# A change to a kernel

A Trainium2 kernel in raw Bass. Each change is traced through the code before it is run; then its result is given, and at the end why.

## The kernel

This version passes the check below. Parts that the changes do not touch are left out, as marked.

~~~python
from contextlib import ExitStack
import numpy as np
import concourse.bass as bass
from concourse import mybir
P = 128
BATCH, SEQ, D = 4, 256, 512
TOK = BATCH * SEQ
HALF = 512
NH = TOK // HALF
KT = D // P
SLOTS = 4
HEADS, HD = 32, 16
# ... lines 13 to 22 left out
GRP2 = 4
LORA = 2.0
RANK = 16
# ... lines 26 to 42 left out
def constants():
    c = np.zeros((P, C_WIDTH), np.float32)
    c[:, C_ID:C_ID + P] = np.eye(P)
    c[:, C_MEAN:C_MEAN + P] = 1.0 / D
# ... lines 47 to 60 left out
    ang = np.outer(np.arange(SEQ, dtype=np.float32), freq).astype(np.float32)
    half = ang[:, np.arange(P) % (HD // 2)].T
    pair = ang[:, (np.arange(P) % HD) // 2].T
    c[:, C_COS0:C_COS0 + SEQ], c[:, C_SIN0:C_SIN0 + SEQ] = np.cos(half), np.sin(half)
    c[:, C_COS1:C_COS1 + SEQ], c[:, C_SIN1:C_SIN1 + SEQ] = np.cos(pair), np.sin(pair)
# ... lines 66 to 69 left out
class Signal:
    def __init__(self, sem):
        self.sem = sem
        self.count = 1
    def reserve(self, n):
        base = self.count
        self.count += n
        return base
class Stage:
    pass
def build(nc, t, out):
    ctx = ExitStack()
    with ctx:
        def sb(name, shape, dt=F32):
            return ctx.enter_context(nc.sbuf_tensor(name, shape, dt))
        signals = []
        def sig(name):
            signals.append(Signal(ctx.enter_context(nc.semaphore(name))))
            return signals[-1]
# ... lines 89 to 98 left out
        b2s = sb("b2s", [P, SLOTS])
        wscale = sb("wscale", [P, 2, F3 // P, KT])
        wscale2 = sb("wscale2", [P, KT, F3 // P])
        xT = sb("xT", [P, KT, TOK])
        xn_hi = sb("xn_hi", [P, KT, TOK], F32R)
        xn_lo = sb("xn_lo", [P, KT, TOK], F32R)
        nat = sb("nat", [P, SLOTS, D])
        w_hi = sb("w_hi", [P, SLOTS, D], F32R)
        w_lo = sb("w_lo", [P, SLOTS, D], F32R)
        arena_at = nc.sbuf_base
        def arena(*tensors):
            with ExitStack() as own:
                made = [own.enter_context(nc.sbuf_tensor(n, s, *(dt or [F32]))) for n, s, *dt in tensors]
            assert nc.sbuf_base == arena_at
            return made
        F11, F14 = -(-F0 // P), F3 // P
        x_nat, = arena(("x_nat", [P, TOK // P, D]))
        cen, sq, inv = arena(("cen", [P, KT, TOK]), ("sq", [P, KT, TOK]), ("inv", [P, TOK]))
        ROWS_DOWN = slice(64, 64 + GROUPS_DOWN)
        h0_hi, h0_lo, sgf0, hot, hot_d, packed, zero, scale, deq = arena(
            ("h0_hi", [P, F11, TOK], F32R), ("h0_lo", [P, F11, TOK], F32R), ("sgf0", [P, 2, NH, HALF]),
            ("hot", [P, F0]), ("hot_d", [P, F0]), ("packed", [P, F0 // PACK], I32),
# ... lines 121 to 129 stand in the diff
            ("at_q", [P, QC, TOK]), ("at_k", [P, QC, TOK]), ("at_v", [P, QC, TOK]),
            ("at_val", [P, TOK // P, QC, HPC, VW]), ("at_km", [P, 2, HPC, SEQ]), ("at_qs", [P, QC, SEQ]),
            ("at_p", [P, 3, 512]), ("at_pt", [P, 2, 512]), ("at_on", [P, 2, 2, P]),
            ("at_lo", [P, QC, TOK], F32R), ("at_small", [P, 64]))
        at_q2, at_k2, at_hi = arena(
# ... lines 135 to 143 stand in the diff
            ("small2", [P, 4, 8]))
        bank = [ctx.enter_context(nc.psum_tensor(f"bank{i}", [P, 512], F32)) for i in range(8)]
        turn_bank = [bank[0], bank[1]]
        acc = [[bank[2], bank[3]], [bank[4], bank[5]]]
        qk_dram = nc.dram_tensor("qk_scratch", (H2, 2, P, TOK), F32).ap()
# ... lines 149 to 155 left out
        loaded = [sig(f"loaded{j}") for j in range(SLOTS)]
# ... lines 157 to 176 left out
        s_ready = sig("s_ready")
# ... lines 178 to 188 left out
        stored = [sig(f"stored{j}") for j in range(SLOTS)]
        norm_done = sig("norm_done")
        v_ready = sig("v_ready")
        v_copied = sig("v_copied")
        small = sig("small")
# ... lines 194 to 208 stand in the diff
        def loop(eng, n, body):
            if n > 2:
                with eng.Fori(0, n) as it:
                    body(it)
# ... lines 213 to 215 left out
        STAGES = ["start", "norm0", "up0", "down0", "in0", "prep0", "att0", "wo0",
                  "norm1", "up1", "down1", "in1", "prep1", "att1", "wo1",
# ... lines 218 to 222 left out
        def join(sp, stage):
            sp.wait_ge(phase, 4 * (STAGES.index(stage) + 1))
# ... lines 225 to 228 left out
        def at(half):
            return slice(half * HALF, (half + 1) * HALF)
        def plan_chunks(n, mode, per_slot):
            s = Stage()
            s.n, s.mode = n, mode
            s.lo0, s.hi0, s.used0 = lo.reserve(n), hi.reserve(n), used.reserve(n)
            s.turned0 = turned.reserve(n if mode != "direct" else 0)
            s.scaled0 = scaled.reserve(n if mode == "scaled" else 0)
            m = n if mode == "dequant" else 0
            s.un0, s.cen0, s.deq0 = unpacked.reserve(m), centred.reserve(m), dequant.reserve(m)
            dmas = per_slot if isinstance(per_slot, list) else [per_slot] * n
            s.dmas = dmas
            s.load0 = [loaded[j].reserve(16 * sum(dmas[j::SLOTS])) for j in range(SLOTS)]
            return s
        def loaded_count(s, i, j):
            if isinstance(i, int):
                return s.load0[j] + 16 * sum(s.dmas[j:i + 1:SLOTS])
            return s.load0[j] + 4 * s.dmas[j] * (i - j) + 16 * s.dmas[j]
        def before(i, n):
            return max(i - n + 1, 0) if isinstance(i, int) else i - n + 1
        def sp_slot(sp, s, i):
            if isinstance(i, int) and i < SLOTS or s.mode == "direct":
                sp.wait_ge(lo.sem, s.lo0 + before(i, SLOTS))
            elif s.mode == "dequant":
                sp.wait_ge(centred.sem, s.cen0 + before(i, SLOTS))
            else:
                sp.wait_ge(turned.sem, s.turned0 + before(i, SLOTS))
        def pool_scale(pool, s, i, j, w, factors):
            pool.wait_ge(loaded[j].sem, loaded_count(s, i, j))
            v = nat[:, j, 0:w].rearrange("p (k c) -> p k c", c=P)
            nc.gpsimd.tensor_tensor(v, v, tail_bcast(factors, P), ALU.mult).then_inc(scaled.sem, 1)
        def pe_turn(pe, s, i, j, views):
# ... lines 261 to 265 left out
            for k, v in enumerate(views):
                rows, width = v.shape[0], v.free_size()
                mm = nc.tensor.transpose(turn_bank[j % 2][0:width, k * P:k * P + rows], v, ident[0:rows, 0:rows])
            mm.then_inc(turned.sem, 1)
        def pe_spread(pe, s, i, j, g, hots, first, kts, cols):
            pe.wait_ge(dequant.sem, s.deq0 + before(i, 2))
            for k, (kt, rows) in enumerate(kts):
                for b, table in ((turn_bank[j % 2], zero), (bank[6 + j % 2], scale)):
                    n = cols.stop - cols.start if isinstance(cols, slice) else P
                    mm = nc.tensor.matmul(b[0:rows, k * P:k * P + n], hots[g, first + kt * P:first + kt * P + rows],
                                          table[g, cols], start=True, stop=True)
            mm.then_inc(turned.sem, 1)
        def dve_dequant(dve, s, i, j, parts):
            dve.wait_ge(loaded[j].sem, loaded_count(s, i, j))
            for n, (r, c) in enumerate(parts):
# ... lines 281 to 286 left out
            for r, c in parts:
                ins = nc.vector.tensor_tensor(deq[r, j % 2, c], nat[r, j, c].bitcast(I32),
                                              turn_bank[j % 2][r, c], ALU.subtract)
            ins.then_inc(centred.sem, 1)
            dve.wait_ge(centred.sem, s.cen0 + i + 1)
            for r, c in parts:
                ins = nc.vector.tensor_tensor(deq[r, j % 2, c], deq[r, j % 2, c],
                                              bank[6 + j % 2][r, c], ALU.mult)
# ... lines 295 to 301 left out
        def act_hi(act, s, i, j, parts):
            if s.mode == "direct":
                act.wait_ge(loaded[j].sem, loaded_count(s, i, j))
                act.wait_ge(used.sem, s.used0 + before(i, SLOTS))
# ... lines 306 to 310 left out
            for r, c in parts:
                ins = nc.scalar.activation(w_hi[r, j, c], src[r, c], ACT.Copy)
            ins.then_inc(hi.sem, 1)
        def dve_lo(dve, s, i, j, parts):
            dve.wait_ge(hi.sem, s.hi0 + i + 1)
            src = chunk_source(s, j)
            for r, c in parts:
                ins = nc.vector.tensor_tensor(w_lo[r, j, c], src[r, c], w_hi[r, j, c].bitcast(F32), ALU.subtract)
            ins.then_inc(lo.sem, 1)
        def pe_chunk(pe, s, i, j, rows, rhs, to, first=True, last=True, more=None):
            pe.wait_ge(lo.sem, s.lo0 + i + 1)
            for half in range(NH):
                for k, n in enumerate(rows):
                    r_hi, r_lo = rhs(k, half)
                    for x, (w, r) in enumerate(((w_hi, r_hi), (w_hi, r_lo), (w_lo, r_hi))):
                        mm = nc.tensor.matmul(to[half][:, :], w[0:n, j, k * P:(k + 1) * P], r,
                                              start=first and k == 0 and x == 0,
                                              stop=last and more is None and k == len(rows) - 1 and x == 2)
                if more is not None:
                    mm = nc.tensor.matmul(to[half][:, :], *more(half), start=False, stop=True)
                if last and half == 0:
                    mm.then_inc(half0.sem, 1)
            mm.then_inc(used.sem, 1)
# ... lines 334 to 382 left out
        def pe_start(pe, s):
            pe.wait_ge(cst_in.sem, cst_in.count)
            pe.wait_ge(x_in.sem, x_in.count)
            for k in range(KT):
                for half in range(NH):
# ... lines 388 to 390 left out
                    for j in range(4):
                        mm = nc.tensor.transpose(turn_bank[n % 2][:, j * P:(j + 1) * P],
                                                 x_nat[:, 4 * half + j, k * P:(k + 1) * P], ident)
                    mm.then_inc(step_a.sem, 1)
        def dve_start(dve, s):
# ... lines 396 to 404 left out
            for k in range(KT):
                for half in range(NH):
                    n = NH * k + half
                    dve.wait_ge(step_a.sem, s.a0 + n + 1)
                    nc.vector.tensor_copy(xT[:, k, at(half)], turn_bank[n % 2][:, :]).then_inc(out_read.sem, 1)
# ... lines 410 to 417 left out
        def pe_end(pe, s):
            for n in range(TOK // P):
                if n >= 2:
                    pe.wait_ge(out_read.sem, s.out0 + n - 1)
                for k in range(KT):
                    mm = nc.tensor.transpose(turn_bank[n % 2][:, k * P:(k + 1) * P],
                                             xT[:, k, n * P:(n + 1) * P], ident)
                mm.then_inc(step_a.sem, 1)
# ... lines 426 to 429 left out
        def sp_end(sp, s):
# ... lines 431 to 433 left out
            sp.wait_ge(io.sem, io.count + 16 * (TOK // P))
# ... lines 435 to 443 left out
        def pe_norm(pe, s):
            mean = cst[:, C_MEAN:C_MEAN + P]
            for half in range(NH):
                for k in range(KT):
                    mm = nc.tensor.matmul(acc[0][half][:, :], mean, xT[:, k, at(half)], start=k == 0, stop=k == KT - 1)
                mm.then_inc(step_a.sem, 1)
            for half in range(NH):
                pe.wait_ge(step_c.sem, s.c0 + half + 1)
                for k in range(KT):
                    mm = nc.tensor.matmul(acc[1][half][:, :], mean, sq[:, k, at(half)], start=k == 0, stop=k == KT - 1)
                mm.then_inc(step_a.sem, 1)
        def dve_norm(dve, s):
            for half in range(NH):
                dve.wait_ge(step_a.sem, s.a0 + half + 1)
                nc.vector.tensor_tensor(cen[:, :, at(half)], xT[:, :, at(half)], bcast(acc[0][half][:, :], KT),
                                        ALU.subtract).then_inc(step_b.sem, 1)
            for half in range(NH):
                dve.wait_ge(step_c.sem, s.c0 + 2 + half + 1)
                nc.vector.reciprocal(inv[:, at(half)], inv[:, at(half)]).then_inc(step_d.sem, 1)
                dve.wait_ge(step_d.sem, s.d0 + 2 * half + 1)
                nc.vector.tensor_tensor(cen[:, :, at(half)], cen[:, :, at(half)], bcast(inv[:, at(half)], KT),
                                        ALU.mult).then_inc(step_d.sem, 1)
        def act_norm(act, s):
            for half in range(NH):
                act.wait_ge(step_b.sem, s.b0 + half + 1)
                nc.scalar.activation(sq[:, :, at(half)], cen[:, :, at(half)], ACT.Square).then_inc(step_c.sem, 1)
# ... lines 470 to 473 left out
            for half in range(NH):
                act.wait_ge(step_d.sem, s.d0 + 2 * half + 2)
                nc.scalar.activation(xn_hi[:, :, at(half)], cen[:, :, at(half)], ACT.Copy).then_inc(step_e.sem, 1)
# ... lines 477 to 512 left out
        def sp_up(sp, s, opening=False):
# ... lines 514 to 545 left out
        def act_up(act, s, opening=False):
            def work(i, j, ft):
                for half in range(NH):
# ... lines 549 to 555 left out
                    else:
                        act.wait_ge(up_read.sem, s.up0 + 2 * ft + half + 1)
                        nc.scalar.activation(s.h[0][:, bass.ds(ft, 1), at(half)].rearrange("p o c -> p (o c)"),
                                             s.hf[:, half, :], ACT.Copy).then_inc(h_hi_done.sem, 1)
# ... lines 560 to 607 left out
        def sp_proj(sp, s, opening=False):
# ... lines 609 to 752 left out
        def pe_prep(pe, s):
# ... lines 754 to 759 left out
            for n in range(2 * s.n_v):
                if n >= 2:
                    pe.wait_ge(v_copied.sem, s.vc0 + n - 1)
                for j in range(4):
                    tt = 4 * (n % 2) + j
                    mm = nc.tensor.transpose(bank[2 + n % 2][:, j * P:(j + 1) * P],
                                             at_v[:, n // 2, tt * P:(tt + 1) * P], ident)
                mm.then_inc(v_ready.sem, 1)
        def seqs(ap):
            return ap.rearrange("p (b s) -> p b s", s=SEQ)
        def dve_prep(dve, s):
            for n, (x, c, half) in enumerate(s.tiles):
# ... lines 772 to 775 left out
                nc.vector.tensor_tensor(rot, seqs(turn_bank[n % 2][:, :]),
                                        bcast(cst[:, s.rope[1]:s.rope[1] + SEQ], 2), ALU.mult).then_inc(step_b.sem, 1)
# ... lines 778 to 794 left out
        STEPS = 6
# ... lines 796 to 807 left out
        def pe_att(pe, s):
            def body(b):
                def scores(n):
                    c, part = divmod(n, STEPS)
                    qt, h, nh = step_heads(part)
                    if n == 0:
                        pe.wait_ge(qs_made.sem, s.qs + b + 1)
# ... lines 815 to 822 left out
                    nc.tensor.matmul(o[:, :, qt * P:keys], ident16[:, :], bcast(mask16[:, :], nh), start=False, stop=True)\
                      .then_inc(s_ready.sem, 1)
                def turns(n):
# ... lines 826 to 828 left out
                    for j in range(4):
                        mm = nc.tensor.transpose(bank[3 + n % 2][:, j * P:(j + 1) * P],
                                                 at_p[:, n % 3, j * P:(j + 1) * P], ident)
                    mm.then_inc(pt_ready.sem, 1)
                def values(n):
                    c, part = divmod(n, STEPS)
                    qt, h, nh = step_heads(part)
# ... lines 836 to 839 left out
                    for x in range(nh):
                        for kb in range(qt + 1):
                            j = x * (qt + 1) + kb
                            v = at_val[:, bass.ds(2 * b + kb, 1), c if s.n_v > 1 else 0, h + x, :]
                            mm = nc.tensor.matmul(o[:, qt, h + x, :], at_pt[:, n % 2, j * P:(j + 1) * P],
                                                  v.rearrange("p o d -> p (o d)"), start=kb == 0, stop=kb == qt)
                    mm.then_inc(pv_done.sem, 1)
                def turn_out(c):
                    pe.wait_ge(o_normed.sem, s.on + QC * b + c + 1)
                    pe.wait_ge(ot_lo.sem, s.tl + QC * b + c)
                    for qt in range(2):
                        mm = nc.tensor.transpose(bank[7][:, qt * P:(qt + 1) * P], at_on[:, c % 2, qt, :], ident)
                    mm.then_inc(ot_ready.sem, 1)
# ... lines 853 to 865 left out
        def dve_att(dve, s):
            def body(b):
                def top(n):
                    qt, h, nh = step_heads(n % STEPS)
                    dve.wait_ge(s_ready.sem, s.sr + ALL_STEPS * b + n + 1)
# ... lines 871 to 873 left out
                def copy(n):
# ... lines 875 to 877 left out
                    nc.vector.tensor_copy(at_pt[:, n % 2, :], bank[3 + n % 2][:, :]).then_inc(pt_copied.sem, 1)
# ... lines 879 to 907 left out
        def act_att(act, s):
            def body(b):
# ... lines 910 to 913 left out
                for n in range(ALL_STEPS):
                    qt, h, nh = step_heads(n % STEPS)
# ... lines 916 to 919 left out
                    for x in range(nh):
                        ins = nc.scalar.activation(at_p[:, n % 3, x * w:(x + 1) * w], bank[n % 3][:, x * w:(x + 1) * w],
# ... lines 922 to 927 left out
        def pool_att(pool, s):
            def body(b):
                pool.wait_ge(s_ready.sem, s.sr + ALL_STEPS * b)
                nc.gpsimd.tensor_copy(at_qs[:, :, :], at_q[:, :, bass.ds(b * SEQ, SEQ)]).then_inc(qs_made.sem, 1)
                for c in range(s.n_k):
                    if c >= 2:
                        pool.wait_ge(s_ready.sem, s.sr + ALL_STEPS * b + STEPS * (c - 1))
                    nc.gpsimd.tensor_tensor(at_km[:, c % 2, :, :], bcast(at_k[:, c, bass.ds(b * SEQ, SEQ)], HPC),
                                            tail_bcast(cst[:, C_HEAD:C_HEAD + HPC], SEQ), ALU.mult)\
                      .then_inc(km_made.sem, 1)
            loop(pool, BATCH, body)
        def plan_qk2():
            s = plan_chunks(2 * H2, "direct", 1)
            n = 4 * H2
            s.half00, s.sq0, s.ssq0 = half0.reserve(2 * H2), sq_done.reserve(n), ssq_done.reserve(n + 1) + 1
            s.small0 = small.reserve(2 * H2)
            s.raw0 = [x.reserve(2 * H2) for x in raw_done]
            s.st0 = [x.reserve(16 * H2 // 2) for x in stored]
            s.rounds, s.tail = H2 // 2, 0
            return s
        def sp_qk2(sp, s, opening=False):
            def load(i, j, h):
                sp_slot(sp, s, i)
                w = t["L2_attn_W" + "qk"[j % 2]].rearrange("(k p) n -> p k n", p=P)
                sp.dma_start(nat[:, j, :].rearrange("p (k c) -> p k c", c=P), w[:, :, bass.ds(h * P, P)])\
                  .then_inc(loaded[j].sem, 16)
            def store(i, j, h):
                sp.wait_ge(raw_done[j % 2].sem, s.raw0[j % 2] + 2 * h + 2)
                sp.dma_start(qk_dram[bass.ds(h, 1), j % 2, :, :].rearrange("o p c -> (o p) c"), raw2[:, j, :])\
                  .then_inc(stored[j].sem, 16)
            up_rounds(sp, s, load, store, opening, LEAD_LOAD)
            for j in range(SLOTS) if not opening else ():
# ... lines 960 to 965 left out
        def act_qk2(act, s, opening=False):
            def work(i, j, h):
                for half in range(NH):
# ... lines 969 to 974 left out
                    nc.scalar.activation(sq2[:, j, at(half)], acc[j % 2][half][:, :], ACT.Square,
                                         bias=b2s[:, j:j + 1]).then_inc(sq_done.sem, 1)
            up_rounds(act, s, lambda i, j, h: act_hi(act, s, i, j, ALL), work, opening)
        def dve_qk2(dve, s, opening=False):
            def ahead(i, j, h):
                nc.vector.tensor_scalar(b2s[:, j:j + 1], cols2[:, j % 2, bass.ds(h, 1)], 0.0, None, ALU.add)\
                  .then_inc(small.sem, 1)
                dve_lo(dve, s, i, j, ALL)
            def work(i, j, h):
                for half in range(NH):
# ... lines 985 to 987 left out
                    nc.vector.tensor_scalar(raw2[:, j, at(half)], acc[j % 2][half][:, :],
                                            cols2[:, j % 2, bass.ds(h, 1)], cols2[:, 3 + j % 2, bass.ds(h, 1)],
                                            ALU.add, ALU.mult).then_inc(raw_done[j % 2].sem, 1)
            up_rounds(dve, s, ahead, work, opening)
        def pool_qk2(pool, s, opening=False):
            def work(i, j, h):
                for half in range(NH):
                    pool.wait_ge(sq_done.sem, s.sq0 + 2 * i + half + 1)
                    pool.wait_ge(ssq_done.sem, s.ssq0 + 2 * i + half)
                    v = ssq[:, j % 2, at(half)]
                    nc.gpsimd.tensor_tensor(v, v, sq2[:, j, at(half)], ALU.add).then_inc(ssq_done.sem, 1)
# ... lines 999 to 1001 left out
        def plan_rms():
            s = Stage()
            s.a0, s.b0, s.c0 = step_a.reserve(4), step_b.reserve(4), step_c.reserve(4)
            return s
        def pe_rms(pe, s):
            for n in range(2):
                for half in range(NH):
                    nc.tensor.matmul(acc[n][half][:, :], cst[:, C_MEAN2:C_MEAN2 + P], ssq[:, n, at(half)],
                                     start=True, stop=True).then_inc(step_a.sem, 1)
        def act_rms(act, s):
            for n in range(2):
                for half in range(NH):
                    act.wait_ge(step_a.sem, s.a0 + 2 * n + half + 1)
                    nc.scalar.activation(rms[:, n, at(half)], acc[n][half][:, :], ACT.Sqrt, bias=eps[:, 1:2])\
                      .then_inc(step_b.sem, 1)
        def dve_rms(dve, s):
            for m in range(KT):
                nc.vector.tensor_scalar(xT[:, m, :], xT[:, m, :], bo2[:, m:m + 1], None, ALU.add)
            for n in range(2):
                for half in range(NH):
                    dve.wait_ge(step_b.sem, s.b0 + 2 * n + half + 1)
                    v = rms[:, n, at(half)]
                    nc.vector.reciprocal(v, v).then_inc(step_c.sem, 1)
            dve.wait_ge(step_c.sem, s.c0 + 2)
            nc.vector.tensor_scalar(rms[:, 0, :], rms[:, 0, :], float(1.0 / np.sqrt(HD2)), None, ALU.mult)
        GSTEPS = GRP2 * BATCH
        HSTEPS = GSTEPS // NH
        GROUPS2 = H2 // GRP2
        WO_SPLIT = (5, 9, 11, 13)
        def plan_att2():
            s = plan_chunks(GROUPS2 * KT, "direct", 1)
            used.count -= GROUPS2 * KT
            n = GROUPS2 * GSTEPS
            s.n = n
            s.sr, s.mx, s.ex, s.nd, s.pr, s.pc, s.pv, s.sm, s.oh, s.ol = (x.reserve(n) for x in (
# ... lines 1037 to 1044 stand in the diff
            s.wd, s.out0 = wo_done.reserve(s.o), out_read.reserve(s.o)
            s.wi = [x.reserve(16 * GROUPS2) for x in wo_in]
            s.wh, s.wl = (x.reserve(GROUPS2 * KT) for x in (wo_hi_done, wo_lo_done))
            return s
        def real(i, n):
            return not isinstance(i, int) or 0 <= i < n
# ... lines 1051 to 1057 left out
        def place(n):
            n %= GSTEPS
            return n // HSTEPS, n % HSTEPS // 2, n % 2
        def wo_place(i):
            return i % (NH * KT) // KT, i % KT
        def sp_att2(sp, s):
            def load_wv(g):
                for k in range(KT):
                    sp.wait_ge(lo.sem, s.lo0 + KT * g - KT + k + 1 if not isinstance(g, int) or g > 0 else s.lo0)
                    sp.dma_start(nat[:, k, :], t["L2_attn_Wv"][k * P:(k + 1) * P, bass.ds(g * GRP2 * HD2, GRP2 * HD2)])\
                      .then_inc(loaded[k].sem, 16)
            def load_wo(g, m):
                if not isinstance(g, int) or g > 0:
                    sp.wait_ge(wo_lo_done.sem, s.wl + KT * (g - 1) + m + 1)
                sp.dma_start(wo_nat[:, m, :].rearrange("p (k c) -> p k c", c=P),
                             t["L2_attn_Wo"].rearrange("(h p) n -> p h n", p=P)
# ... lines 1074 to 1085 stand in the diff
                for e in range(8):
                    if real(8 * g + e + 2, s.q):
                        load_qk(g, e + 2)
                    if e == 0 and real(g, GROUPS2):
# ... lines 1090 to 1094 left out
                    load_wo(g + 1, 2)
            groups(sp, body)
        def pe_att2(pe, s):
            def scores(g, n):
# ... lines 1099 to 1112 stand in the diff
                part = n % 2
                tt = i % 8 if isinstance(i, int) else (4 + n // 2) % 8
                if n in (8, 9):
                    pe.wait_ge(lo.sem, s.lo0 + KT * (g + 1) + 2 * part + 2)
                if part == 0 and real(i - 1, s.v):
                    pe.wait_ge(v_copied.sem, s.vc + i)
                for k in (2 * part, 2 * part + 1):
                    for y, (a, w) in enumerate(((xn_hi, w_hi), (xn_lo, w_hi), (xn_hi, w_lo))):
                        mm = nc.tensor.matmul(bank[3][:, :], a[:, k, tt * P:(tt + 1) * P], w[:, k, :],
                                              start=k == 0 and y == 0, stop=k == KT - 1 and y == 2)
                mm.then_inc((v_half, v_ready)[part].sem, 1)
            def turns(g, n):
# ... lines 1125 to 1128 left out
                for kb in range(2):
                    for qt in range(2):
                        mm = nc.tensor.transpose(bank[2][:, kb * SEQ + qt * P:kb * SEQ + (qt + 1) * P],
                                                 p2[:, n % 4, qt, kb * P:(kb + 1) * P], ident)
                mm.then_inc(pt_ready.sem, 1)
            def project(g, n):
# ... lines 1135 to 1144 left out
                for k in (2 * part, 2 * part + 1):
                    for y, (w, o) in enumerate(((wo_hi, o2_hi), (wo_hi, o2_lo), (wo_lo, o2_hi))):
                        mm = nc.tensor.matmul(bank[6 + m % 2][:, :], w[:, m, k * P:(k + 1) * P], o[:, half, k, :],
                                              start=k == 0 and y == 0, stop=k == GRP2 - 1 and y == 2)
                if part == 1:
                    mm.then_inc(wo_done.sem, 1)
            def outputs(g, n):
                i = GSTEPS * g + n
                half, x, b = place(n)
# ... lines 1154 to 1158 left out
                for kb in range(2):
                    mm = nc.tensor.matmul(bank[4 + n % 2][:, 0:SEQ], val2[:, half, 2 * b + kb, x * HD2:(x + 1) * HD2],
                                          pt2[:, n % 2, kb, :], start=kb == 0, stop=kb == 1)
                mm.then_inc(pv_done.sem, 1)
# ... lines 1163 to 1176 left out
        def act_att2(act, s):
            def high_part(g, n):
                i = GSTEPS * g + n
                half, x, b = place(n)
                act.wait_ge(pv_done.sem, s.pv + i + 1)
                if n == 0:
                    act.wait_ge(bias_in.sem, s.bv + g + 1)
                if n % HSTEPS == 0 and real(2 * g + half - 2, 2 * GROUPS2):
# ... lines 1185 to 1196 stand in the diff
                if real(i - 4, s.n):
                    act.wait_ge(pt_ready.sem, s.pr + i - 3)
                for qt in range(2):
                    ins = nc.scalar.activation(p2[:, n % 4, qt, :], bank[n % 2][:, qt * SEQ:(qt + 1) * SEQ], ACT.Exp,
                                               bias=small2[:, n % 4, qt:qt + 1], accum_out=small2[:, n % 4, 2 + qt:3 + qt])
                ins.then_inc(exp_done.sem, 1)
            def copy_values(g, n):
# ... lines 1204 to 1208 left out
                nc.scalar.activation(val2[:, tt // 4, tt % 4, :], bank[3][:, :], ACT.Copy).then_inc(v_copied.sem, 1)
            def split_wv(g, ks, done):
                for k in ks:
# ... lines 1212 to 1216 left out
                    nc.scalar.activation(w_hi[:, k, :], nat[:, k, :], ACT.Copy).then_inc(hi.sem, 1)
            def split_wo(g, m):
                act.wait_ge(wo_in[m].sem, s.wi[m] + 16 * g + 16)
                if real(g - 1, GROUPS2):
                    act.wait_ge(wo_done.sem, s.wd + 8 * g - 4 + m + 1)
                nc.scalar.activation(wo_hi[:, m, :], wo_nat[:, m, :], ACT.Copy).then_inc(wo_hi_done.sem, 1)
            def body(g):
                for n in range(GSTEPS):
# ... lines 1225 to 1232 stand in the diff
                        exps(g + (n + 2) // GSTEPS, (n + 2) % GSTEPS)
                    if n % 2 == 1 and real(8 * g + 4 + n // 2, s.v):
                        copy_values(g, n)
                    if n == 7 and real(g + 1, GROUPS2):
# ... lines 1237 to 1240 left out
        def dve_att2(dve, s):
            def norm(g, n):
                i = GSTEPS * g + n
                dve.wait_ge(exp_done.sem, s.ex + i + 1)
                nc.vector.reciprocal(small2[:, n % 4, 4:6], small2[:, n % 4, 2:4]).then_inc(small.sem, 1)
                dve.wait_ge(small.sem, s.sm + i + 1)
                nc.vector.tensor_tensor(p2[:, n % 4, :, :], p2[:, n % 4, :, :], tail_bcast(small2[:, n % 4, 4:6], SEQ),
                                        ALU.mult).then_inc(norm_done.sem, 1)
            def top(g, n):
                dve.wait_ge(s_ready.sem, s.sr + GSTEPS * g + n + 1)
                nc.vector.tensor_reduce(small2[:, n % 4, 0:2], bank[n % 2][:, :].rearrange("p (q k) -> p q k", q=2),
                                        AX.X, ALU.max, negate=True).then_inc(max_done.sem, 1)
            def low_part(g, n):
                half, x, b = place(n)
                dve.wait_ge(o_hi_done.sem, s.oh + GSTEPS * g + n + 1)
                v = slice(b * SEQ, (b + 1) * SEQ)
                nc.vector.scalar_tensor_tensor(o2_lo[:, half, x, v], bank[4 + n % 2][:, 0:SEQ], bv2[:, x:x + 1],
                                               o2_hi[:, half, x, v].bitcast(F32), ALU.add, ALU.subtract)\
                  .then_inc(o_lo_done.sem, 1)
            def copy(g, n):
# ... lines 1261 to 1264 left out
                nc.vector.tensor_copy(pt2[:, n % 2, :, :], bank[2][:, :].rearrange("p (k q) -> p k q", k=2))\
                  .then_inc(pt_copied.sem, 1)
            def add(g, n):
                half, m = wo_place(2 + n // 2)
                dve.wait_ge(wo_done.sem, s.wd + 8 * g - 6 + n // 2 + 1)
                nc.vector.tensor_tensor(xT[:, m, at(half)], bank[6 + m % 2][:, :], xT[:, m, at(half)], ALU.add)\
                  .then_inc(out_read.sem, 1)
            def split(hi_sem, count, hi_part, lo_part, src, lo_sem):
                dve.wait_ge(hi_sem, count)
                nc.vector.tensor_tensor(lo_part, src, hi_part.bitcast(F32), ALU.subtract).then_inc(lo_sem, 1)
# ... lines 1275 to 1277 left out
            def body(g):
                for n in range(GSTEPS):
                    i = GSTEPS * g + n
                    if n == 2 and real(g, GROUPS2):
                        if real(g - 1, GROUPS2):
                            dve.wait_ge(o_lo_done.sem, s.ol + GSTEPS * g)
                        nc.vector.tensor_scalar(bv2[:, :], cols2[:, 2, bass.ds(GRP2 * g, GRP2)], 0.0, None, ALU.add)\
# ... lines 1285 to 1299 left out
                        split_wv(g + 1, (0, 1))
                    if n in WO_SPLIT and real(g, GROUPS2):
                        m = WO_SPLIT.index(n)
                        split(wo_hi_done.sem, s.wh + KT * g + m + 1, wo_hi[:, m, :], wo_lo[:, m, :], wo_nat[:, m, :],
# ... lines 1304 to 1325 stand in the diff
            for dst, name in ((b13[0:RANK, 0:F0], "B1"), (b13[32:32 + RANK, 0:F0], "B3"), (b2[:, :], "B2")):
                sp.dma_start(dst, t[f"L2_ffn_lora_{name}"].rearrange("o r -> r o"), allow_slow_non_contiguous=True)\
                  .then_inc(adapters_in.sem, 16)
                adapters_in.count += 16
        def pool_adapters(pool):
            nc.gpsimd.memset(b13[:, :], 0.0).then_inc(cleared.sem, 1)
        def rhs_xn(k, half, rows):
            return xn_hi[:, k, at(half)], xn_lo[:, k, at(half)]
        def rhs_out(k, half, rows):
            return at_hi[:, k, at(half)], at_lo[:, k, at(half)]
        def dest(x, c, b=None, factor=1.0):
            return lambda half: (x[:, c, at(half)], b, factor)
# ... lines 1338 to 1343 left out
        def qkv1():
            w = t["L1_attn_w_qkv"]
            found = []
            for c in range(QC):
                q = rows_chunk(w, 0, tile=c, to=dest(at_q, c, bias1[:, c:c + 1]))
                q["loads"] = [(slot(slice(kv * HD, (kv + 1) * HD), slice(0, D)),
                               w[(kv * QC + c) * HD:(kv * QC + c + 1) * HD, :]) for kv in range(KV1)]
                found.append(q)
            for n, x in enumerate((at_k, at_v)):
                found.append(rows_chunk(w, D + n * P, tile=QC + n, to=dest(x, 0, bias1[:, QC + n:QC + n + 1])))
            return found
        def qkv3():
            found = [rows_chunk(t["L3_attn_wq_w"], c * P, tile=c, to=dest(at_q, c, bias3[:, c:c + 1])) for c in range(QC)]
            for n, (x, name) in enumerate(((at_k, "wk"), (at_v, "wv"))):
                c = rows_chunk(t["L3_attn_wq_w"], 0, tile=QC + n, to=dest(x, 0, bias3[:, QC + n:QC + n + 1]))
                c["loads"] = [(slot(slice(r * HD, (r + 1) * HD), slice(0, D)), t[f"L3_attn_{name}_w"]) for r in range(DUP)]
# ... lines 1360 to 1373 left out
        def adapter_chunks():
            c = rows_chunk(t["L2_ffn_w1"], 0, tile=0)
            c["loads"] = [(slot(slice(r, r + RANK), slice(0, D)), t[f"L2_ffn_lora_{n}"]) for r, n in ((0, "A1"), (32, "A3"))]
            c["to"] = lambda half: (low[0:48, at(half)], None, 1.0)
            return [c]
        def adapters_down():
            found = down_chunks(t["L2_ffn_lora_A2"], F0)
            for c in found:
                c["to"] = lambda half: (low[0:RANK, at(half)], None, LORA)
            return found
        start = plan_start()
        tables_up = plan_tables([(slice(0, GROUPS_UP), "gate", hot, 0, D, F0),
                                 (slice(32, 32 + GROUPS_UP), "up", hot, D, D, F0)])
        tables_down = plan_tables([(ROWS_DOWN, "down", hot_d, 0, F0, D)])
# ... lines 1388 to 1401 left out
        wo1 = plan_proj(wo(t["L1_attn_w_o"], bias1, True), "turn", KT, rhs_out, "dve")
        norms.append(plan_norm())
        low_in = plan_proj(adapter_chunks(), "turn", 1, rhs_xn, "act")
        up2 = plan_up(F0, "turn", 1, t["L2_ffn_w1"], t["L2_ffn_w3"], (h2_hi, h2_lo), sgf2, adapters=True)
        low_down = plan_proj(adapters_down(), "turn", 1, h_of((h2_hi, h2_lo)), "act")
        down2 = plan_proj(down_chunks(t["L2_ffn_w2"], F0, more=lambda m: lambda half: (
            b2[:, m * P:(m + 1) * P], low[0:RANK, at(half)])), "turn", KT, h_of((h2_hi, h2_lo)), "dve")
# ... lines 1409 to 1421 left out
        def _(sp):
# ... lines 1423 to 1427 left out
            sp_proj(sp, down0)
            sp_proj(sp, in0, True)
            sp_proj(sp, in0)
            sp_proj(sp, wo0, True)
# ... lines 1432 to 1437 stand in the diff
            sp_proj(sp, in1)
# ... lines 1439 to 1446 stand in the diff
            sp_proj(sp, low_down, True)
            sp_proj(sp, low_down)
            sp_proj(sp, down2, True)
            sp_proj(sp, down2)
            sp_qk2(sp, qk2, True)
            sp_qk2(sp, qk2)
            join(sp, "rms2")
# ... lines 1454 to 1464 left out
        def _(pe):
# ... lines 1466 to 1499 left out
            pe_proj(pe, wo1, True)
            barrier(pe, "att1")
            pe_proj(pe, wo1)
            pe_proj(pe, low_in, True)
            barrier(pe, "wo1")
# ... lines 1505 to 1545 left out
        def _(act):
# ... lines 1547 to 1583 left out
            barrier(act, "wo1")
# ... lines 1585 to 1623 left out
        def _(dve):
# ... lines 1625 to 1658 left out
            dve_proj(dve, wo1, True)
            barrier(dve, "att1")
            dve_proj(dve, wo1)
            dve_proj(dve, low_in, True)
            barrier(dve, "wo1")
# ... lines 1664 to 1705 left out
        def _(pool):
# ... lines 1707 to 1718 left out
            pool_prep(pool, prep0)
            barrier(pool, "prep0")
            pool_att(pool, att0)
            barrier(pool, "att0")
# ... lines 1723 to 1728 stand in the diff
            pool_proj(pool, down1)
            barrier(pool, "down1")
            pool_proj(pool, in1)
            barrier(pool, "in1")
            pool_prep(pool, prep1)
            barrier(pool, "prep1")
            pool_att(pool, att1)
            barrier(pool, "att1")
# ... lines 1737 to 1743 stand in the diff
            pool_up(pool, up2)
            barrier(pool, "up2")
            pool_proj(pool, low_down)
            barrier(pool, "low_down")
# ... lines 1748 to 1771 left out
def kernel(**inputs):
# ... lines 1773 to 1780 left out
    out = nc.dram_tensor("out", (BATCH, SEQ, D), F32, kind="ExternalOutput").ap()
    build(nc, t, out)
    return run_bass_kernel_spmd(nc, [arrays], core_ids=[0]).results[0]["out"]
~~~

## The check

Each version is built for the chip and then run in the instruction-level simulator with its race detector on. The run must end, and the outputs must be finite and agree with the reference within bounds. A version can fail by a data race, a semaphore race, a deadlock, NaN or inf, wrong values, a read of memory that it has not written, or a refusal by the build. The simulator fills memory that was never written with NaN and refuses most reads of bytes that still belong to an earlier tile. The race detector takes semaphore waits and drains, with what follows from them, as order. Queue order serves between TensorE's matmuls and transposes, except in the row-tile case below; on another engine it does not order a compute instruction's write after an earlier compute instruction's read, whatever the distance. It also counts as data races, when nothing orders them, two engines on one PSUM bank and 32-partition quadrant, reads included; two matmuls from different row tiles of one tiling mode into one bank and quadrant; and two Pool instructions in which different Q7 cores both read or both write the same 16 partitions, the cores being counted from each operand's start partition. A wait on an engine's compute instruction covers its earlier compute instructions. Most reads of SBUF or PSUM bytes last written under another tensor's name are refused, padding included.

## Change 1, to the kernel above

~~~diff
--- before.py
+++ after.py
@@ -121,9 +121,9 @@
             ("zero", [P, F0]), ("scale", [P, F0]), ("deq", [P, 2, D]))
         h1_hi, h1_lo, sgf1 = arena(
             ("h1_hi", [P, F11, TOK], F32R), ("h1_lo", [P, F11, TOK], F32R), ("sgf1", [P, 2, NH, HALF]))
-        h2_hi, h2_lo, sgf2, b13, b13s, low, b2 = arena(
+        h2_hi, h2_lo, sgf2, _, b13, b13s, low, b2 = arena(
             ("h2_hi", [P, F11, TOK], F32R), ("h2_lo", [P, F11, TOK], F32R), ("sgf2", [P, 2, NH, HALF]),
-            ("b13", [48, F11 * P]), ("b13s", [48, SLOTS, P]), ("low", [48, TOK]), ("b2", [RANK, D]))
+            ("pad2", [P, 4 * TOK]), ("b13", [48, F11 * P]), ("b13s", [48, SLOTS, P]), ("low", [48, TOK]), ("b2", [RANK, D]))
         h3_hi, h3_lo, sgf3 = arena(
             ("h3_hi", [P, F14, TOK], F32R), ("h3_lo", [P, F14, TOK], F32R), ("sgf3", [P, 2, NH, HALF]))
         at_q, at_k, at_v, at_val, at_km, at_qs, at_p, at_pt, at_on, at_lo, at_small = arena(
@@ -135,9 +135,8 @@
             ("at_q2", [P, QC, TOK]), ("at_k2", [P, QC, TOK]), ("at_hi", [P, QC, TOK], F32R))
         rms, ssq, raw2, sq2 = arena(
             ("rms", [P, 2, TOK]), ("ssq", [P, 2, TOK]), ("raw2", [P, SLOTS, TOK]), ("sq2", [P, SLOTS, TOK]))
-        (rms_, qk_raw, qk_hi, qk_lo, val2, p2, pt2, bv2, o2_hi, o2_lo, wo_nat, wo_hi, wo_lo, small2) = arena(
-            ("rms_", [P, 2, TOK]), ("qk_raw", [P, 2, 2, HALF]),
-            ("qk_hi", [P, 2, 2, HALF], F32R), ("qk_lo", [P, 2, 2, HALF], F32R),
+        (rms_, qk2_in, val2, p2, pt2, bv2, o2_hi, o2_lo, wo_nat, wo_hi, wo_lo, small2) = arena(
+            ("rms_", [P, 2, TOK]), ("qk2_in", [P, GRP2, 2, HALF]),
             ("val2", [P, NH, HALF // P, GRP2 * HD2]), ("p2", [P, 4, 2, SEQ]), ("pt2", [P, 2, 2, SEQ]),
             ("bv2", [P, GRP2]), ("o2_hi", [P, NH, GRP2, HALF], F32R), ("o2_lo", [P, NH, GRP2, HALF], F32R),
             ("wo_nat", [P, KT, GRP2 * P]), ("wo_hi", [P, KT, GRP2 * P], F32R), ("wo_lo", [P, KT, GRP2 * P], F32R),
@@ -194,15 +193,13 @@
         sq_done = sig("sq_done")
         raw_done = [sig("raw_q_done"), sig("raw_k_done")]
         ssq_done = sig("ssq_done")
-        qk_in = [sig(f"qk_in{j}") for j in range(2)]
+        qk_in = [sig(f"qk_in{j}") for j in range(GRP2)]
         v_half = sig("v_half")
         wo_in = [sig(f"wo_in{j}") for j in range(KT)]
         wo_hi_done = sig("wo_hi_done")
         wo_lo_done = sig("wo_lo_done")
         wo_done = sig("wo_done")
         qk_scaled = sig("qk_scaled")
-        qk_hi_done = sig("qk_hi_done")
-        qk_lo_done = sig("qk_lo_done")
         bias_in = sig("bias_in")
         o_hi_done = sig("o_hi_done")
         o_lo_done = sig("o_lo_done")
@@ -1037,8 +1034,8 @@
                 s_ready, max_done, exp_done, norm_done, pt_ready, pt_copied, pv_done, small, o_hi_done, o_lo_done))
             s.bv = bias_in.reserve(GROUPS2)
             s.q = n // 2
-            s.qi = [x.reserve(16 * s.q // 2) for x in qk_in]
-            s.qs, s.qh, s.ql = (x.reserve(s.q) for x in (qk_scaled, qk_hi_done, qk_lo_done))
+            s.qi = [x.reserve(16 * s.q // GRP2) for x in qk_in]
+            s.qs = qk_scaled.reserve(s.q)
             s.v = GROUPS2 * NH * (HALF // P)
             s.vh, s.vr, s.vc = (x.reserve(s.v) for x in (v_half, v_ready, v_copied))
             s.o = GROUPS2 * NH * KT
@@ -1074,12 +1071,12 @@
                              [:, bass.ds(GRP2 * g, GRP2), m * P:(m + 1) * P]).then_inc(wo_in[m].sem, 16)
             def load_qk(g, e):
                 q = 8 * g + e
-                if not isinstance(q, int) or q >= 2:
-                    sp.wait_ge(qk_lo_done.sem, s.ql + q - 1)
+                if real(q - GRP2, s.q):
+                    sp.wait_ge(s_ready.sem, s.sr + 2 * (q - GRP2) + 2)
                 half, x, _ = place(2 * e)
                 h = GRP2 * (g + e // 8) + x
-                sp.dma_start(qk_raw[:, e % 2, :, :], qk_dram[bass.ds(h, 1), :, :, at(half)]
-                             .rearrange("o n p c -> (o p) n c")).then_inc(qk_in[e % 2].sem, 16)
+                sp.dma_start(qk2_in[:, x, :, :], qk_dram[bass.ds(h, 1), :, :, at(half)]
+                             .rearrange("o n p c -> (o p) n c")).then_inc(qk_in[x].sem, 16)
             def body(g):
                 if real(g + 1, GROUPS2):
                     load_wv(g + 1)
@@ -1099,14 +1096,13 @@
                 i = GSTEPS * g + n
                 _, x, b = place(n)
                 if b == 0:
-                    pe.wait_ge(qk_lo_done.sem, s.ql + 8 * g + n // 2 + 1)
+                    pe.wait_ge(qk_scaled.sem, s.qs + 8 * g + n // 2 + 1)
                 if real(i - 2, s.n):
                     pe.wait_ge(exp_done.sem, s.ex + i - 1)
                 for qt in range(2):
                     q = slice(b * SEQ + qt * P, b * SEQ + (qt + 1) * P)
-                    for y, (a, c) in enumerate(((qk_hi, qk_hi), (qk_hi, qk_lo), (qk_lo, qk_hi))):
-                        mm = nc.tensor.matmul(bank[n % 2][:, qt * SEQ:(qt + 1) * SEQ], a[:, x % 2, 0, q],
-                                              c[:, x % 2, 1, b * SEQ:(b + 1) * SEQ], start=y == 0, stop=y == 2)
+                    mm = nc.tensor.matmul(bank[n % 2][:, qt * SEQ:(qt + 1) * SEQ], qk2_in[:, x, 0, q],
+                                          qk2_in[:, x, 1, b * SEQ:(b + 1) * SEQ], start=True, stop=True)
                 mm.then_inc(s_ready.sem, 1)
             def values(g, n):
                 i = 8 * g + 4 + n // 2
@@ -1185,12 +1181,6 @@
                     act.wait_ge(wo_done.sem, s.wd + 8 * g + 4 * half - 4)
                 nc.scalar.activation(o2_hi[:, half, x, b * SEQ:(b + 1) * SEQ], bank[4 + n % 2][:, 0:SEQ], ACT.Identity,
                                      bias=bv2[:, x:x + 1]).then_inc(o_hi_done.sem, 1)
-            def split_qk(g, e):
-                q = 8 * g + e
-                act.wait_ge(qk_scaled.sem, s.qs + q + 1)
-                if real(q - 2, s.q):
-                    act.wait_ge(s_ready.sem, s.sr + 2 * q - 2)
-                nc.scalar.activation(qk_hi[:, e % 2, :, :], qk_raw[:, e % 2, :, :], ACT.Copy).then_inc(qk_hi_done.sem, 1)
             def exps(g, n):
                 i = GSTEPS * g + n
                 act.wait_ge(max_done.sem, s.mx + i + 1)
@@ -1225,8 +1215,6 @@
                     i = GSTEPS * g + n
                     if real(i - 2, s.n):
                         high_part(g + (n - 2) // GSTEPS, (n - 2) % GSTEPS)
-                    if n % 2 == 0 and real(8 * g + n // 2 + 2, s.q):
-                        split_qk(g + (n // 2 + 2) // 8, (n // 2 + 2) % 8)
                     if n == 8 and real(g + 1, GROUPS2):
                         split_wv(g + 1, (2, 3), (v_ready.sem, s.vr + 8 * g + 8))
                     if real(i + 2, s.n):
@@ -1304,22 +1292,13 @@
                               wo_lo_done.sem)
             groups(dve, body)
         def pool_att2(pool, s):
-            def scale_qk(g, e):
-                q = 8 * g + e
-                pool.wait_ge(qk_in[e % 2].sem, s.qi[e % 2] + 64 * g + 16 * (e // 2 + 1))
-                half, _, _ = place(2 * e)
-                v = qk_raw[:, e % 2, :, :]
-                nc.gpsimd.tensor_tensor(v, v, rms[:, :, at(half)], ALU.mult).then_inc(qk_scaled.sem, 1)
-            def split_qk(g, e):
-                pool.wait_ge(qk_hi_done.sem, s.qh + 8 * g + e + 1)
-                nc.gpsimd.tensor_tensor(qk_lo[:, e % 2, :, :], qk_raw[:, e % 2, :, :], qk_hi[:, e % 2, :, :].bitcast(F32),
-                                        ALU.subtract).then_inc(qk_lo_done.sem, 1)
             def body(g):
                 for e in range(8):
-                    if real(8 * g + e + 1, s.q):
-                        scale_qk(g + (e + 1) // 8, (e + 1) % 8)
                     if real(8 * g + e, s.q):
-                        split_qk(g, e)
+                        half, x, _ = place(2 * e)
+                        pool.wait_ge(qk_in[x].sem, s.qi[x] + 32 * g + 16 * half + 16)
+                        v = qk2_in[:, x, :, :]
+                        nc.gpsimd.tensor_tensor(v, v, rms[:, :, at(half)], ALU.mult).then_inc(qk_scaled.sem, 1)
             groups(pool, body)
         def sp_adapters(sp):
             sp.wait_ge(cleared.sem, 3)
@@ -1432,6 +1411,7 @@
             sp_proj(sp, wo0)
             sp_up(sp, up1, True)
             sp_up(sp, up1)
+            sp_adapters(sp)
             sp_proj(sp, down1, True)
             sp_proj(sp, down1)
             sp_proj(sp, in1, True)
@@ -1439,8 +1419,6 @@
             sp_proj(sp, wo1, True)
             sp_proj(sp, wo1)
             sp_proj(sp, low_in, True)
-            join(sp, "wo1")
-            sp_adapters(sp)
             sp_proj(sp, low_in)
             sp_up(sp, up2, True)
             sp_up(sp, up2)
@@ -1723,6 +1701,7 @@
             pool_proj(pool, wo0)
             barrier(pool, "wo0")
             pool_norm(pool, norms[1])
+            pool_adapters(pool)
             barrier(pool, "norm1")
             pool_up(pool, up1)
             barrier(pool, "up1")
@@ -1737,7 +1716,6 @@
             pool_proj(pool, wo1)
             barrier(pool, "wo1")
             pool_norm(pool, norms[2])
-            pool_adapters(pool)
             barrier(pool, "norm2")
             pool_proj(pool, low_in)
             barrier(pool, "low_in")
~~~

### Trace

1. The hunks in order:
   - The `h2` arena gains an unnamed `pad2` [P, 4*TOK] before `b13`, `b13s`, `low`, `b2`.
   - The last arena drops `qk_raw`, `qk_hi`, `qk_lo` and gains `qk2_in` [P, GRP2, 2, HALF].
   - `qk_in` grows to 4 semaphores; `qk_hi_done` and `qk_lo_done` go.
   - `plan_att2` reserves 16*s.q//4 on each `qk_in`.
   - `load_qk` uses slot x and waits on `s_ready`.
   - `scores` waits on `qk_scaled` and issues one fp32 matmul per qt into bank[n % 2].
   - ScalarE's `split_qk` and its call go.
   - Pool keeps only the scaling, in place.
   - `sp_adapters` moves from after `join(sp, "wo1")` to after `sp_up(sp, up1)`.
   - `pool_adapters` moves from stage norm2 to stage norm1.

2. New layout of the h2 arena. TOK = 1024. F11 is `-(-F0 // P)`; the value of F0 is left out, and the name and the sibling F14 point to 11. `h2_hi` and `h2_lo` take 11*4096 = 45056 bytes each, and `sgf2` takes 2*2*512*4 = 8192, ending at 98304. `pad2` takes 16384, ending at 114688. `b13` is 114688..120320, `b13s` ends at 122368, `low` at 126464, `b2` at 128512. That is bytes per partition; the `h3` arena already takes 2*57344+8192 = 122880.

3. Removed splits in attention 2. Can `qk2_in` slots collide? place(2e) gives x = 2e % 8 // 2 = e % 4, half = e // 4. Loads q = 0..3 fill slots 0..3; load q = 4 waits for `s_ready` of base + 2*(0)+2, meaning both batches of scores for q 0 are past. q = 5 waits for base+4, and a middle load q = 12 for base + 18, the end of q = 8. For e+2 = 8 or 9 the half comes from `n %= GSTEPS` and h from `g + e // 8`, consistent with the next group. The slot is free when it is refilled.

4. Pool's count: for g = 0, slot x, half 0 it waits for base + 16; half 1 for base + 32; g = 1 half 0 for base + 48. Each slot receives 2 loads of 16 a group, so 32 a group matches `16 * s.q // GRP2` = 32*GROUPS2. Can two loads on one `qk_in` be in flight together? The second follows `s_ready`, which follows `qk_scaled`, which follows the wait for the first load. This closes the semaphore race.

5. Scores: the wait is base + 8g + n//2 + 1 at b == 0, one scaling for two steps. For n = 0 it needs 1, for n = 14 it needs 8. The matmul has both operands fp32 in SBUF, 128 partitions, 256 columns at PSUM column 0 or 256; start and stop are both true, so a cleared bit from the second qt harms nothing since neither region accumulates later. The bank's reader is released by the retained `exp_done` wait. Pool's three operands are SBUF and same-shaped [P, 2, 512]. `qk2_in` bytes are first written by the load under that name.

6. Does SP stall itself? Load 8g+e+2 waits for scores of q 8g+e-2. Those need loads already issued by SP. The opening two loads sit in left-out lines, and the old code had the same lead of two. No cycle appears in the printed lines.

7. The moved adapter loads. `pool_adapters` memsets `b13` after `barrier(pool, "wo0")`, so attention 0 is past; the norm arena takes only 16384+16384+4096 = 36864. `sp_adapters` waits `cleared.sem, 3`, then issues three DMAs to `b13[0:RANK, 0:F0]`, `b13[32:48, 0:F0]` and `b2`. The other increments of `cleared` are left out. During up1 and down1 the `h1` arena reaches 98304, below 114688. That much is disjoint.

8. Now `b13` must survive in1, prep1, att1 and wo1, which formerly came before its load. What reaches 114688 there? The attention arena, with QC = 4 and HPC = 8 (128 partitions / HD 16), is: `at_q`, `at_k`, `at_v` 49152; `at_val` 8*4*8*VW*4 = 1024*VW; `at_km` 16384; `at_qs` 4096; `at_p` 6144; `at_pt` 4096; `at_on` 2048; `at_lo` 16384; `at_small` 256. VW is left out but holds at least HD = 16. With 16: 65536, 81920, 86016, 92160, 96256, 98304, then `at_lo` 98304..114688, then `at_small` 114688..114944.

9. So with VW = 16 the pad covers exactly `at_lo`, and `at_small` lies on the first 64 columns of `b13`. With VW = 17 (a ones column) `at_lo` ends at 115712 and its last 1024 bytes lie on `b13` too, with `at_small` behind it. Does some VW avoid the overlap? Only one below 16, which cannot hold a head's values. The writes to `at_small` are in left-out lines of the attention stage; the tensor likely holds the maxima of that softmax.

10. Is the overlap ordered? The adapter DMAs increment only `adapters_in`. The old `join(sp, "wo1")` that held them behind attention 1 is removed. The barriers' phase counts 4 per stage, one each for the four compute engines, so DMA completion is not in it. A later `loaded` wait does not help: the Trainium skill's DMA page says completion is not FIFO per issuing engine. No printed line before att1 waits on `adapters_in`; its natural waiter is the consumer of `b13` in up2. VectorE's or ScalarE's write into `at_small` on partitions 0..15 and 32..47 therefore meets the DMA's write unordered.

11. Even if an unseen wait ordered them, `b13` columns 0..63 would hold attention statistics when up2 reads them. `b13` is memset before att1 and never refilled, so that read would be of bytes last written under another name. That failure comes later, in up2.

12. The other moves: `b2` at 126464 lies above the attention arena for VW up to 27, and `low` is written only in low_in. The attention 2 arena shrinks, 24576 bytes for 16384. Neither adds a fault.

13. Weighing: the query and key rewrite closes in slots, counts and banks. The moved adapters do not: the pad ends 256 bytes short of the attention arena at the least. The unordered DMA write against attention 1's write is met first; the foreign-name read in up2 would follow if an unseen wait gave an order. The forecast is a data race.

Verdict before the run: it fails with a data race (chance of passing: 10 in 100).

### Result

The version read memory that it had not written, or went out of bounds.

~~~text
RuntimeError: Attempt to read data for sbuf tensor b13 (id: 44) accessed memory that's potentially conflicting with
  - at_lo (line 111, 
~~~

## Trying a fix

Steps 9 and 11 found it: `b13` (id 44) is refused because `at_lo` last wrote its bytes. Line 111 is `arena`'s allocation of `at_lo`; the message breaks off there. `at_lo` beyond 114688 means VW above 16. Only `b13` and `b2`, loaded early, need addresses above attention.

~~~diff
--- before.py
+++ after.py
@@ -122,7 +122,7 @@
         h1_hi, h1_lo, sgf1 = arena(
             ("h1_hi", [P, F11, TOK], F32R), ("h1_lo", [P, F11, TOK], F32R), ("sgf1", [P, 2, NH, HALF]))
-        h2_hi, h2_lo, sgf2, _, b13, b13s, low, b2 = arena(
+        h2_hi, h2_lo, sgf2, b13s, low, _, b13, b2 = arena(
             ("h2_hi", [P, F11, TOK], F32R), ("h2_lo", [P, F11, TOK], F32R), ("sgf2", [P, 2, NH, HALF]),
-            ("pad2", [P, 4 * TOK]), ("b13", [48, F11 * P]), ("b13s", [48, SLOTS, P]), ("low", [48, TOK]), ("b2", [RANK, D]))
+            ("b13s", [48, SLOTS, P]), ("low", [48, TOK]), ("pad2", [P, 4 * TOK]), ("b13", [48, F11 * P]), ("b2", [RANK, D]))
         h3_hi, h3_lo, sgf3 = arena(
             ("h3_hi", [P, F14, TOK], F32R), ("h3_lo", [P, F14, TOK], F32R), ("sgf3", [P, 2, NH, HALF]))
~~~

The arena total is unchanged, so it still fits. `b13` starts at 120832 and `b2` stays at 126464; with the likely VW of 17 attention ends at 115968, and VW up to 21 stays clear. `b13s` and `low` return below attention's end, as before the change, and likely get written only after wo1. The hidden VW and an attention 2 fault not yet reached remain the risks; neither outweighs the closed overlap. Chance of passing: 82 in 100.

The patched version passed the check.

The pass confirms that `b13` and `b2` now lie clear of what other tensors write between their load and their last read. It does not measure VW: 17 and the F11 behind the addresses rest on left-out lines. The patched version was not run on a chip. The patch cures the fault by separating the bytes, adds no waits, and keeps the early loads and the arena's total. The qk rewrite also passed, but no run tested it alone.

## Why change 1 failed

The rule is the check's: most reads of bytes last written under another tensor's name are refused. It reaches `b13` because all arenas start at the same base and nothing refills the table between attention 1 and up2.

In the earlier passing kernel `join(sp, "wo1")` and the memset in stage norm2 kept the clearing and the load behind attention 1.

A chip would be harmed too: wherever attention 1 writes after the load, the first columns of the adapter weights in `b13` would be replaced by attention values.

The trace in hindsight. Step 13 ranked the faults wrongly. Step 9 had the overlap of `at_lo` with `b13`, and step 11 had the refused read, but step 13 put the unordered DMA write first.

That rested on step 10: "A later `loaded` wait does not help". The page's warning concerns a later DMA with k = 1 against an earlier one with k = 16. As the Trainium skill's DMA page also states, the semaphore write lands only after every earlier write from that DMA engine, across its queues. `b13[0:RANK, 0:F0]` has slowest dimension 16 on both sides, and the later weight loads are likely over 128 or 16 rows, so both likely run on all 16 engines. A full wait on a later load would then cover the adapter data. The failing run agrees: it reported the refused read and no race; the patched version has no shared bytes there. The read in up2 needed no such argument, because it fails on every order in which attention 1 writes after the load.

Step 11 put attention statistics, which means `at_small`, in columns 0..63, while the message names `at_lo`. Step 12 said that `low` is written only in low_in, but `adapters_down` also sends its result to `low[0:RANK, at(half)]` in low_down. Both stages follow attention 1, so its finding that `low` adds no fault stands.

To carry over. When a load into an overlaid arena is moved to an earlier stage, add up in bytes every arena used between the load and its last read. If one of their tensors is written on the loaded bytes by an instruction that is ordered after the load's completion, and nothing refills them before the read, expect the refused read; if nothing gives that order, the race is met first.
